# A change to a kernel

A Trainium2 kernel in raw Bass. Each change is traced through the code before it is run; then its result is given, and at the end why.

## The inputs

The reference program's inputs, by name, type and shape:

~~~text
L0_attn_x: float32 [4, 1024, 128]
L0_attn_Wq: float32 [2, 128, 128]
L0_attn_Wk: float32 [128, 128]
L0_attn_Wv: float32 [128, 128]
L0_attn_Wo: float32 [128, 256]
L0_ffn_wg1: float32 [128, 32]
L0_ffn_bg1: float32 [32]
L0_ffn_wg2: float32 [32, 40]
L0_ffn_bg2: float32 [40]
L0_ffn_We: float32 [20, 128, 128]
L0_ffn_be: float32 [20, 128]
L1_attn_W_in: float32 [384, 128]
L1_attn_W_out: float32 [128, 128]
L1_attn_ln_g: float32 [128]
L1_attn_ln_b: float32 [128]
L1_ffn_w1: float32 [4, 128, 512]
L1_ffn_b1: float32 [4, 512]
L1_ffn_w2: float32 [4, 512, 128]
L1_ffn_b2: float32 [4, 128]
L1_ffn_wr: float32 [128, 4]
L1_ffn_br: float32 [4]
L2_attn_q_w: float32 [128, 128]
L2_attn_q_b: float32 [128]
L2_attn_k_w: float32 [128, 128]
L2_attn_k_b: float32 [128]
L2_attn_v_w: float32 [128, 128]
L2_attn_v_b: float32 [128]
L2_attn_out_w: float32 [128, 128]
L2_attn_out_b: float32 [128]
L2_attn_rel_emb: float32 [32, 16]
L2_attn_grep_w: float32 [8, 8]
L2_attn_grep_b: float32 [8]
L2_attn_grep_a: float32 [16]
L2_ffn_w_q: float32 [2048, 128]
L2_ffn_keys: float32 [8, 32, 2, 128]
L2_ffn_expert_down: float32 [1024, 128]
L2_ffn_expert_up: float32 [1024, 128]
L2_ffn_norm_w: float32 [128]
L3_attn_A: float32 [64, 64]
L3_attn_Bm: float32 [128, 64]
L3_attn_W_imp: float32 [128, 64]
L3_attn_W_router: float32 [64, 128]
L3_attn_compress: float32 [64, 128, 128]
L3_attn_K: float32 [4096, 128]
L3_attn_V: float32 [4096, 128]
L3_ffn_gate_w: float32 [8, 128]
L3_ffn_expert_bias: float32 [8]
L3_ffn_w_up: float32 [8, 176, 128]
L3_ffn_w_down: float32 [8, 128, 176]
L3_ffn_shared_w_up: float32 [176, 128]
L3_ffn_shared_w_down: float32 [128, 176]
~~~

## The kernel

This version passes the check below. Parts that the changes do not touch are left out, as marked.

~~~python
from contextlib import ExitStack
import concourse.bass as bass
from concourse import mybir
import numpy as np
F32 = mybir.dt.float32
BF16 = mybir.dt.bfloat16
U32 = mybir.dt.uint32
ALU = mybir.AluOpType
ACT = mybir.ActivationFunctionType
AX = mybir.AxisListType
P = 128
B = 4
# ... lines 13 to 16 left out
PER_HALF = HALF // P
# ... lines 18 to 20 left out
        self.sem, self.per, self.unit, self.ahead = room.sem(name), per, unit, int(ahead)
# ... lines 22 to 62 left out
class Steps:
    def __init__(self, eng, sem):
        self.eng, self.sem, self.n = eng, sem, 0
    def do(self, instruction):
        self.n += 1
        return instruction.then_inc(self.sem, 1)
# ... lines 69 to 71 left out
    def link(self, instruction):
        self.do(instruction)
        self.settle()
# ... lines 75 to 90 left out
    def sb(self, name, shape, dtype=F32):
        return self.ctx.enter_context(self.nc.sbuf_tensor(f"{self.stage}_{name}", shape, dtype))
    def psum(self, name, shape, dtype=F32):
        return self.ctx.enter_context(self.nc.psum_tensor(f"{self.stage}_{name}", shape, dtype))
    def sem(self, name):
        sem = self.nc.alloc_semaphore(f"{self.stage}_{name}")
        self.sems.append(sem)
        return sem
# ... lines 99 to 106 left out
        self.c, self.at = c, {n: room.sb(n, list(c[n].shape)) for n in c}
# ... lines 108 to 141 left out
def rsqrt_on_pool(steps, pool, out, value, plus_eps, eps, power):
    steps.link(pool.tensor_tensor(plus_eps, value, eps, ALU.add))
    return pool.tensor_tensor(out, plus_eps, power, ALU.pow)
# ... lines 145 to 152 left out
def causal_attention_stage(nc, x_in, x_out, c, next_weights, next_x):
    HEADS = 2
    UNITS = TILES
    PAIRS = [(u + 2) // 2 for u in range(UNITS)]
    with ExitStack() as ctx:
# ... lines 158 to 164 left out
        power = m.sb("power", [P, 1]); eps = m.sb("eps", [P, 1])
# ... lines 166 to 178 left out
        plus_eps = m.sb("plus_eps", [P, 2]); rstd = m.sb("rstd", [P, 2])
# ... lines 180 to 183 left out
        consts = m.event("consts", 0, 16); tables_in = m.event("tables_in", 0, 16); built = m.sem("built"); passed = m.sem("passed")
# ... lines 185 to 197 left out
        moments_ready = m.event("moments_ready", UNITS)
        rstd_ready = m.event("rstd_ready", UNITS)
        y_ready = m.event("y_ready", 1)
# ... lines 201 to 206 left out
        def _(sp):
# ... lines 208 to 213 left out
            def next_batch(b, following):
# ... lines 215 to 218 left out
                sp.wait_ge(y_ready.sem, y_ready.value(b, 1))
# ... lines 220 to 231 left out
        def _(pool):
            steps = Steps(pool, pool_steps)
            pool.memset(power[:], -0.5).then_inc(built, 1)
            pool.memset(eps[:], LN_EPS).then_inc(built, 1)
            pool.wait_ge(consts.sem, 16 * len(loads))
            pool.tensor_copy(ident_b[:], ident[:]).then_inc(built, 1)
            pool.tensor_copy(mask_b[:], mask_f[:]).then_inc(built, 1)
            pool.wait_ge(built, 4)
            with pool.Fori(0, B) as b:
# ... lines 241 to 247 left out
                for u in range(UNITS):
                    s = u % 2
                    pool.wait_ge(moments_ready.sem, moments_ready.value(b, u + 1))
                    rsqrt_on_pool(steps, pool, rstd[:, s:s + 1], moments[:, s, 1:2],
                                                plus_eps[:, s:s + 1], eps[:], power[:]).then_inc(rstd_ready.sem, rstd_ready.unit)
                steps.restart()
        @block.scalar
        def _(act):
            with act.Fori(0, B) as b:
# ... lines 257 to 267 left out
                def exps(u):
                    s, keys = u % 2, (u + 1) * P
                    for h in range(HEADS):
                        act.wait_ge(maxed.sem, maxed.value(b, u * HEADS + h + 1))
                        act.activation(probs[:, s, h, 0:keys], scores[:, h, 0:keys], ACT.Exp,
                                                bias=neg_max[:, s, h:h + 1],
# ... lines 274 to 289 left out
        def _(dve):
            steps = Steps(dve, dve_steps)
            dve.wait_ge(tables_in.sem, 16 * len(tables))
            with dve.Fori(0, B) as b:
# ... lines 294 to 316 left out
                def residual(u):
# ... lines 318 to 328 left out
                    norm_stats(steps, dve, r[:, s:s + 1, :], stats[:, :, :], moments[:, s:s + 1, :]).then_inc(moments_ready.sem, moments_ready.unit)
# ... lines 330 to 352 left out
                normalise(UNITS - 1).then_inc(y_ready.sem, y_ready.unit)
                steps.restart()
        @block.tensor
        def _(pe):
            pe.wait_ge(consts.sem, 16 * len(loads))
            pe.wait_ge(built, 4)
# ... lines 359 to 432 left out
def gated_experts_and_linear_attention_stage(nc, x_in, x_out, fetched, first_x, c, next_weights, next_x):
# ... lines 434 to 446 left out
    with ExitStack() as ctx:
        m = Room(ctx, nc, "ml")
        wg1, bg1, wg2, we, be, ident = (fetched.at[n] for n in ("wg1", "bg1", "wg2", "we", "be", "ident"))
        power = m.sb("power", [P, 2 * TILES]); eps = m.sb("eps", [P, PER_HALF]); eps_l2 = m.sb("eps_l2", [P, 2 * TILES])
# ... lines 451 to 458 left out
        moments = m.sb("moments", [P, 2, 2]); plus_eps = m.sb("plus_eps", [P, 2])
        rstd = m.sb("rstd", [P, 2])
# ... lines 461 to 466 left out
        minus_mean = m.sb("minus_mean", [P, 2]); mid_offset = m.sb("mid_offset", [P, 2, 2]); minus_one = m.sb("minus_one", [P, 2])
# ... lines 468 to 480 left out
        built = m.sem("built"); consts = m.sem("consts")
# ... lines 482 to 487 left out
        moments_ready, rstd_ready, mid_ready = (m.sem(n) for n in ("moments_ready", "rstd_ready", "mid_ready"))
        mid_moments_ready, mid_offset_ready, xn_ready, doubled, kv_ready, inv_ready = (
            m.sem(n) for n in ("mid_moments_ready", "mid_offset_ready", "xn_ready", "doubled", "kv_ready", "inv_ready"))
        w_sum_ready, r2_ready, moments2_ready, rstd2_ready, y_ready = (
            m.sem(n) for n in ("w_sum_ready", "r2_ready", "moments2_ready", "rstd2_ready", "y_ready"))
# ... lines 493 to 495 left out
        def after(eng, sem, count):
            if count > 0:
                eng.wait_ge(sem, count)
# ... lines 499 to 559 left out
        def half_of(g):
            return slice(g * PER_HALF, (g + 1) * PER_HALF)
# ... lines 562 to 592 left out
        def _(sp):
            def load(b):
                if b > 1:
                    sp.wait_ge(V.free.sem, taken_from_V("bias", (b - 1) * PER_BATCH - 1))
                sp.dma_start(x[b % 2][:], x_in[b]).then_inc(x_loaded[b % 2], 16)
            def store(b, g):
                sp.wait_ge(y_ready, b * HALVES + g + 1)
                sp.dma_start(x_out[b][:, half_of(g), :], y[:, g]).then_inc(stored[g], 16)
# ... lines 601 to 613 left out
        def _(pool):
            steps = Steps(pool, pool_steps)
            pool.memset(power[:], -0.5).then_inc(built, 1)
            pool.memset(eps[:], LN_EPS).then_inc(built, 1)
            pool.memset(eps_l2[:], EPS_L2).then_inc(built, 1)
            pool.memset(minus_one[:], -1.0).then_inc(built, 1)
            pool.wait_ge(built, 5)
# ... lines 621 to 628 left out
            def root(w):
                pool.wait_ge(moments_ready, w + 1)
                rsqrt_on_pool(steps, pool, rstd[:], moments[:, :, 1], plus_eps[:], eps[:, 0:2], power[:, 0:2]).then_inc(rstd_ready, 1)
            def mid_root(w):
# ... lines 633 to 638 left out
                pool.tensor_tensor(mid_offset[:, w % 2], minus_mean[:], mid_rstd[:, w % 2], ALU.mult).then_inc(mid_offset_ready, 1)
            def lengths(b, part):
# ... lines 641 to 645 left out
                rsqrt_on_pool(steps, pool, inv[:, b % 2, :, tiles], norms[:, b % 2, :, tiles], plus_eps_l2[:].rearrange(wide, a=2)[:, :, tiles],
                              eps_l2[:].rearrange(wide, a=2)[:, :, tiles], power[:].rearrange(wide, a=2)[:, :, tiles]).then_inc(inv_ready, 1)
            def root2(b, g):
                pool.wait_ge(moments2_ready, b * HALVES + g + 1)
                rsqrt_on_pool(steps, pool, rstd2[:, g], moments2[:, g, :, 1], plus_eps2[:, g], eps[:], power[:, 0:PER_HALF]).then_inc(rstd2_ready, 1)
# ... lines 651 to 670 left out
        def _(act):
# ... lines 672 to 676 left out
            def take_hT(b, g):
                act.wait_ge(A.full.sem, A.to_take(0))
                bank = A.take()
                act.activation(hT[0:H, b % 2, g * HALF:(g + 1) * HALF], bank[0:H, :], ACT.Gelu, bias=bg1[:]).then_inc(A.free.sem, 1)
# ... lines 681 to 698 left out
            def normalise_mid(w):
                b = w // PER_BATCH
                act.wait_ge(mid_offset_ready, w + 1)
                for i, t in enumerate(tiles_of(w)[1]):
                    ins = act.activation(xn[:, w % 2, i, :], mid[:, b % 2, t, :], ACT.Identity,
                                         bias=mid_offset[:, w % 2, i:i + 1], scale=mid_rstd[:, w % 2, i:i + 1])
# ... lines 705 to 710 left out
            def take_xnT(w):
# ... lines 712 to 715 left out
                act.activation(xnT[:, w % 2, :], bank[:, 0:2 * P], ACT.Identity, bias=shift[:], scale=gain[:]).then_inc(A.free.sem, 1)
# ... lines 717 to 766 left out
        def _(dve):
            steps = Steps(dve, dve_steps)
            dve.memset(hT[H:H + 1, :, :], 1.0).then_inc(built, 1)
            def route(b):
# ... lines 771 to 778 left out
                steps.do(dve.tensor_tensor(chosen[:], logits[:], spread(best[:, :, 1], 2, E), ALU.is_ge))
            def gate(b):
                dve.wait_ge(exps_ready, b + 1)
                steps.link(dve.tensor_reduce(total[:], exps[:], AX.X, ALU.add))
                steps.do(dve.reciprocal(inv_total[:], total[:]))
# ... lines 784 to 795 left out
            def add_outs(w, n):
# ... lines 797 to 799 left out
                for e in range(n * PER_FILL, (n + 1) * PER_FILL):
                    at = e % PER_FILL * P
                    for i, t in enumerate(tiles):
# ... lines 803 to 807 left out
                        elif n == VECTOR_FILLS[0]:
                            dve.wait_ge(V.free.sem, taken_from_V("bias", w))
# ... lines 810 to 814 left out
            def close(w):
# ... lines 816 to 820 left out
                norm_stats(steps, dve, r[:, w % 2], stats[:], moments[:]).then_inc(moments_ready, 1)
            def normalise(w):
                b, tiles = tiles_of(w)
                dve.wait_ge(rstd_ready, w + 1)
                norm_apply(dve, mid[:, b % 2, pair_of(w), :], r[:, w % 2], moments[:], rstd[:]).then_inc(mid_ready, 1)
# ... lines 826 to 833 left out
            def close_out(b, g):
# ... lines 835 to 838 left out
                after(dve, y_ready, (b - 1) * HALVES + g + 1 if b else 0)
# ... lines 840 to 852 left out
            def normalise_out(b, g):
                dve.wait_ge(rstd2_ready, b * HALVES + g + 1)
                after(dve, stored[g], 16 * b)
                norm_apply(dve, y[:, g], r2[:, g], moments2[:, g], rstd2[:, g]).then_inc(y_ready, 1)
            route(0)
            gate(0)
            for w in range(SLOTS):
                b, k = divmod(w, PER_BATCH)
# ... lines 861 to 890 left out
        def _(pe):
# ... lines 892 to 910 left out
            def route(b):
                if b == 0:
                    pe.wait_ge(built, 5)
# ... lines 914 to 975 left out
            for w in range(SLOTS):
                b, k = divmod(w, PER_BATCH)
# ... lines 978 to 1002 left out
def experts_and_across_batches_stage(nc, x_in, x_out, fetched, first_x, c, next_weights, next_x, next_w_sim):
# ... lines 1004 to 1012 left out
    UNITS = TILES
    WORK = UNITS * CHUNKS
    with ExitStack() as ctx:
# ... lines 1016 to 1019 left out
        power = m.sb("power", [P, S]); eps = m.sb("eps", [P, S])
        gelu_b1 = m.sb("gelu_b1", [P, CHUNKS, E])
        idle = m.sb("idle", [E, P]); offset = m.sb("offset", [E, P]); idle_all = m.sb("idle_all", [P, P])
# ... lines 1023 to 1027 left out
        r = m.sb("r", [P, S, P]); stats = m.sb("stats", [P, S, 6]); moments = m.sb("moments", [P, S, 2])
        plus_eps = m.sb("plus_eps", [P, S]); rstd = m.sb("rstd", [P, S])
        y1 = m.sb("y1", [P, S, P])
        w = m.sb("w", [P, COLS]); qw = m.sb("qw", [P, P]); bias = m.sb("bias", [P, COLS]); qb = m.sb("qb", [P, P])
# ... lines 1032 to 1047 left out
        consts = m.sem("consts"); built = m.sem("built"); cleared = m.sem("cleared")
# ... lines 1049 to 1054 left out
        shifted_ready, exps_ready, gates_ready, began, moments_ready, rstd_ready, y1_ready = (
            m.sem(n) for n in ("shifted_ready", "exps_ready", "gates_ready", "began", "moments_ready", "rstd_ready", "y1_ready"))
        base_ready, gate_ready, biased_ready, exps2_ready, probs_ready, weighed, context_ready = (
            m.sem(n) for n in ("base_ready", "gate_ready", "biased_ready", "exps2_ready", "probs_ready", "weighed", "context_ready"))
        moments2_ready, rstd2_ready, y_ready, handed_on = (
            m.sem(n) for n in ("moments2_ready", "rstd2_ready", "y_ready", "handed_on"))
        dve_steps, pool_steps = m.sem("dve_steps"), m.sem("pool_steps")
        loads = [(w[:, 0:3 * P], c["w"]), (qw[:], c["qw"]), (bias[:, 0:3 * P], c["bias"]), (qb[:], c["qb"]),
# ... lines 1063 to 1066 left out
        def after(eng, sem, count):
            if count > 0:
                eng.wait_ge(sem, count)
# ... lines 1070 to 1108 left out
        def _(sp):
# ... lines 1110 to 1114 left out
            def store(t):
                sp.wait_ge(y_ready, t + 1)
# ... lines 1117 to 1129 left out
        def _(pool):
            steps = Steps(pool, pool_steps)
            pool.memset(power[:], -0.5).then_inc(built, 1)
            pool.memset(eps[:], LN_EPS).then_inc(built, 1)
            pool.wait_ge(built, 2)
            pool.wait_ge(consts, 16 * len(loads))
            def root1(t):
                pool.wait_ge(moments_ready, t + 1)
                rsqrt_on_pool(steps, pool, rstd[:], moments[:, :, 1], plus_eps[:], eps[:], power[:]).then_inc(rstd_ready, 1)
# ... lines 1139 to 1143 left out
            def root2(t):
                pool.wait_ge(moments2_ready, t + 1)
                rsqrt_on_pool(steps, pool, rstd2[:], moments2[:, :, 1], plus_eps2[:], eps[:], power[:]).then_inc(rstd2_ready, 1)
# ... lines 1147 to 1154 left out
            def hand_on(t):
                pool.wait_ge(y_ready, t + 1)
# ... lines 1157 to 1170 left out
        def _(act):
# ... lines 1172 to 1176 left out
            def take_hidden(t, n):
                act.wait_ge(A.full.sem, A.to_take(0))
                bank = A.take()
                act.activation(hT[:, (t * CHUNKS + n) % (LAG + 1), :], bank[:], ACT.Gelu, bias=b1[:, n:n + 1]).then_inc(A.free.sem, 1)
# ... lines 1181 to 1228 left out
        def _(dve):
            steps = Steps(dve, dve_steps)
            def route(t):
# ... lines 1232 to 1236 left out
                for s in range(S):
                    steps.do(dve.max(best[:, s, :], logits[:, s, :]))
                steps.settle()
                dve.tensor_tensor(shifted[:], logits[:, :, 0:E], spread(best[:, :, 0], 2, E), ALU.subtract).then_inc(shifted_ready, 1)
                steps.do(dve.tensor_tensor(chosen[:], logits[:, :, 0:E], spread(best[:, :, 1], 2, E), ALU.is_ge))
            def gates_of(t):
# ... lines 1243 to 1246 left out
                steps.link(dve.reciprocal(inv_chosen[:], sum_chosen[:]))
# ... lines 1248 to 1271 left out
            def close1(t):
                dve.wait_ge(O.free.sem, taken_from_O(t, E - 1))
                norm_stats(steps, dve, r[:], stats[:], moments[:]).then_inc(moments_ready, 1)
            def normalise1(t):
                dve.wait_ge(rstd_ready, t + 1)
                after(dve, base_ready, t)
                norm_apply(dve, y1[:], r[:], moments[:], rstd[:]).then_inc(y1_ready, 1)
            def add_qkv_bias(t):
                if t == 0:
                    dve.wait_ge(w_ready, 1)
                for s in range(S):
                    dve.wait_ge(V.full.sem, V.to_take(0))
                    bank = V.take()
                    dve.tensor_tensor(qkv[:, s, :], bank[:, 0:COLS], bias[:], ALU.add).then_inc(V.free.sem, 1)
            def score(t):
                dve.wait_ge(V.free.sem, taken_from_V("qkv", t, S - 1))
                after(dve, context_ready, t)
                for i in range(S):
                    steps.do(dve.tensor_tensor(product[:, i, :].rearrange("p (j n) -> p j n", j=S),
# ... lines 1291 to 1294 left out
            def bias_scores(t):
                dve.wait_ge(gate_ready, t + 1)
                steps.link(dve.tensor_scalar(gate[:], gate[:], 1.0, None, ALU.add))
                steps.do(dve.reciprocal(ga[:], gate[:, :, :, 0]))
                steps.link(dve.reciprocal(gb[:], gate[:, :, :, 1]))
# ... lines 1300 to 1309 left out
            def probabilities(t):
                dve.wait_ge(exps2_ready, t + 1)
                steps.link(dve.tensor_reduce(total[:], probs[:].rearrange("p i j h -> p i h j"), AX.X, ALU.add))
                steps.link(dve.reciprocal(inv[:], total[:]))
# ... lines 1314 to 1321 left out
            def close2(t):
# ... lines 1323 to 1325 left out
                after(dve, y_ready, t)
# ... lines 1327 to 1329 left out
            def normalise2(t):
# ... lines 1331 to 1333 left out
                norm_apply(dve, y[:, t % 2], r2[:], moments2[:], rstd2[:]).then_inc(y_ready, 1)
            def add_idle():
# ... lines 1336 to 1339 left out
                dve.tensor_tensor(offset[:], b2[:], idle[:], ALU.subtract).then_inc(idle_ready, 1)
# ... lines 1341 to 1345 left out
            def prepare_blocks():
# ... lines 1347 to 1349 left out
                steps.do(dve.tensor_scalar(w[:, 0:P], w[:, 0:P], SCALE, None, ALU.mult))
                steps.do(dve.tensor_scalar(bias[:, 0:P], bias[:, 0:P], SCALE, None, ALU.mult))
                steps.do(dve.tensor_reduce(grep_b2[:], grep_b[:].rearrange("p (a e) -> p a e", a=2), AX.X, ALU.add))
            def prepare_gates():
# ... lines 1354 to 1358 left out
                dve.tensor_scalar(bias[:, G0:COLS], bank[:, 0:2 * HEADS], SCALE, None, ALU.mult).then_inc(V.free.sem, 1)
                dve.wait_ge(V.free.sem, taken_from_V("gates_b"))
                steps.settle()
                gate_bias = bias[:, G0:COLS].rearrange("p (h a) -> p h a", a=2)
                dve.tensor_tensor(gate_bias, gate_bias, spread(grep_b2[:], 1, HEADS), ALU.add).then_inc(w_ready, 1)
            steps.do(dve.memset(ones[:], 1.0))
            steps.do(dve.memset(logits[:], -3e38))
            steps.do(dve.memset(gelu_b1[:], 0.0))
# ... lines 1367 to 1412 left out
        def _(pe):
# ... lines 1414 to 1435 left out
            def output(t, n):
                e, k = divmod(n, PER_EXPERT)
# ... lines 1438 to 1454 left out
            def offsets(t):
# ... lines 1456 to 1458 left out
                for s in range(S):
                    ins = pe.matmul(bank[:, s * P:(s + 1) * P], gT[:, t % 2, s * P:(s + 1) * P], offset[:], start=True, stop=True)
# ... lines 1461 to 1495 left out
            def similarities():
# ... lines 1497 to 1500 left out
                for n in range(2 * KEY_HEADS):
                    for upper in range(2):
                        first = place_of_keys(*divmod(n, 2), upper)
# ... lines 1504 to 1508 left out
            for t in range(UNITS + 2):
                for n in range(CHUNKS):
# ... lines 1511 to 1540 left out
                    if LAG <= done < WORK + LAG:
                        output(*divmod(done - LAG, CHUNKS))
def product_keys_stage(nc, x_in, x_out, fetched, first_x, w_sim, next_weights, next_x):
# ... lines 1544 to 1554 left out
    ALL = B * TILES
    GROUPS = B * HALVES
    PER_FILL = HEADS
    BUILT = [(t, h) for t in range(ALL) for h in range(HEADS)]
# ... lines 1559 to 1562 left out
    with ExitStack() as ctx:
        m = Room(ctx, nc, "pk")
        down, up, gain, ident, corners = (fetched.at[n] for n in ("down", "up", "gain", "ident", "corners"))
        power = m.sb("power", [P, TILES]); eps = m.sb("eps", [P, TILES])
# ... lines 1567 to 1571 left out
        plus_eps = m.sb("plus_eps", [P, PER_HALF]); plus_eps_rms = m.sb("plus_eps_rms", [P, TILES])
# ... lines 1573 to 1582 left out
        moments = m.sb("moments", [P, PER_HALF, 2]); rstd = m.sb("rstd", [P, PER_HALF])
# ... lines 1584 to 1588 left out
        built = m.sem("built"); laid = m.sem("laid")
# ... lines 1590 to 1596 left out
        moments_ready, rstd_ready, y_ready = (m.sem(n) for n in ("moments_ready", "rstd_ready", "y_ready"))
        dve_steps, pool_steps = m.sem("dve_steps"), m.sem("pool_steps")
        def after(eng, sem, count):
            if count > 0:
                eng.wait_ge(sem, count)
        def gelus_beside(t):
            if t == 0:
                return []
            g, k = divmod(t + PER_HALF - 1, PER_HALF)
            return [(g, k * PER_TILE + i) for i in range(PER_TILE)] if g < GROUPS else []
        def fills_of_A():
# ... lines 1608 to 1611 left out
            for t in range(ALL):
                beside = [("gelu", g, ch) for g, ch in gelus_beside(t)]
                if t + 2 < ALL:
# ... lines 1615 to 1619 left out
                if t + 2 < ALL:
# ... lines 1621 to 1629 left out
        def half_of(g):
            return slice(g % HALVES * PER_HALF, (g % HALVES + 1) * PER_HALF)
# ... lines 1632 to 1636 left out
        def _(sp):
# ... lines 1638 to 1640 left out
            def store(g):
                sp.wait_ge(y_ready, g + 1)
                sp.dma_start(x_out[g // HALVES][:, half_of(g), :], y[:, g % 2]).then_inc(stored[g % 2], 16)
            load(1)
            next_weights.load(sp)
            for g in range(GROUPS):
                if g % HALVES == 1 and g // HALVES + 2 < B:
                    load(g // HALVES + 2)
                if g == GROUPS - 1:
# ... lines 1650 to 1653 left out
            for g in range(2):
                sp.wait_ge(stored[g], 16 * GROUPS // 2)
        @block.gpsimd
        def _(pool):
            steps = Steps(pool, pool_steps)
            pool.memset(power[:], -0.5).then_inc(built, 1)
            pool.memset(eps[:], LN_EPS).then_inc(built, 1)
            pool.memset(eps_rms[:], EPS).then_inc(built, 1)
            pool.wait_ge(built, 3)
            def norm(b):
                pool.wait_ge(squared, b + 1)
                rsqrt_on_pool(steps, pool, inv[:], mean_sq[:], plus_eps_rms[:], eps_rms[:], power[:]).then_inc(inv_ready, 1)
            def rsqrt(g):
                pool.wait_ge(moments_ready, g + 1)
                rsqrt_on_pool(steps, pool, rstd[:], moments[:, :, 1], plus_eps[:], eps[:, 0:PER_HALF],
                              power[:, 0:PER_HALF]).then_inc(rstd_ready, 1)
# ... lines 1670 to 1676 left out
            rsqrt(GROUPS - 1)
        @block.scalar
        def _(act):
# ... lines 1680 to 1740 left out
            for t in range(ALL):
                b, at = divmod(t, TILES)
                chained = t + 2 < ALL
# ... lines 1744 to 1762 left out
        def _(dve):
# ... lines 1764 to 1770 left out
            def tops_of(t, heads):
                dve.wait_ge(A.free.sem, taken_from_A("sims", t, 0))
                for h in heads:
                    for s in range(2):
                        steps.do(dve.max(tops[:, h, s, :], keys_of(sims[:, t % KEPT], h, s)))
# ... lines 1776 to 1783 left out
            def pairs_of(t):
                steps.settle()
                steps.do(dve.tensor_reduce(largest[:], tops[:].rearrange("p h s k -> p h (s k)"), AX.X, ALU.max,
                                           apply_absolute_value=True))
                steps.do(dve.tensor_tensor(pairs[:], spread(tops[:, :, 0, :], 3, TOP),
                                           spread(tops[:, :, 1, :], 2, TOP), ALU.add))
            def best_of(t):
                steps.settle()
                for h in range(HEADS):
                    steps.do(dve.max(best[:, h, :], pairs[:, h].rearrange("p a b -> p (a b)")))
# ... lines 1794 to 1805 left out
            def weigh(t):
                g, at = divmod(t, PER_HALF)
# ... lines 1808 to 1811 left out
            def finish(g):
                dve.wait_ge(up_full, g + 1)
                after(dve, rstd_ready, g)
                dve.tensor_tensor(r[:], to_dve[:].rearrange("p (t d) -> p t d", d=P),
                                  x[g // HALVES % 2][:, half_of(g), :], ALU.add).then_inc(up_free, 1)
                dve.wait_ge(up_free, g + 1)
                norm_stats(steps, dve, r[:], stats[:], moments[:]).then_inc(moments_ready, 1)
            def normalise(g):
                dve.wait_ge(rstd_ready, g + 1)
                after(dve, stored[g % 2], 16 * (g // 2))
                norm_apply(dve, y[:, g % 2], r[:], moments[:], rstd[:]).then_inc(y_ready, 1)
# ... lines 1823 to 1830 left out
            for t in range(ALL):
                b, at = divmod(t, TILES)
                more = t + 1 < ALL
                for h in range(HEADS):
# ... lines 1835 to 1837 left out
                    if t + 2 < ALL:
# ... lines 1839 to 1862 left out
            weigh(ALL - 1)
            finish(GROUPS - 1)
            normalise(GROUPS - 1)
            steps.restart()
        @block.tensor
        def _(pe):
# ... lines 1869 to 1877 left out
            def score(t):
                b, at = divmod(t, TILES)
# ... lines 1880 to 1882 left out
            def transpose_parts(t, s):
                pe.wait_ge(low_ready, t + 1)
                bank = claim_A()
                for n in range(PER_FILL):
                    h, c = divmod(s * PER_FILL + n, FILLS)
# ... lines 1888 to 1892 left out
            def project_down(numbers):
                for g, ch in numbers:
                    b, half = divmod(g, HALVES)
# ... lines 1896 to 1922 left out
            def project_up(t):
                g, i = divmod(t, PER_HALF)
# ... lines 1925 to 1942 left out
            for t in range(ALL):
                b, at = divmod(t, TILES)
                chained = t + 2 < ALL
# ... lines 1946 to 1964 left out
            pe.wait_ge(weighed_ready, ALL)
            project_up(ALL - 1)
def top_keys_stage(nc, x_in, x_out, fetched, first_x, c, next_weights, next_x):
# ... lines 1968 to 1975 left out
    ALL = B * TILES
    GROUPS = B * HALVES
    KEPT = 4
    SLOTS = 8
# ... lines 1980 to 1985 stand in the diff
        m = Room(ctx, nc, "tk")
        bmT, a_first, aT_first, w_imp, router, ident = (fetched.at[n] for n in ("bmT", "a", "aT", "w_imp", "router", "ident"))
        powers = [m.sb(f"powers{i}", [STATE, n, STATE]) for i, n in enumerate(RADIX)]; power_T = m.sb("power_T", [STATE, STATE])
        inputs = m.sb("inputs", [P, FIRST, STATE])
# ... lines 1990 to 1997 stand in the diff
        state = m.sb("state", [STATE, B]); state_wide = m.sb("state_wide", [STATE, HALVES, P])
        importance = m.sb("importance", [P, B, TILES]); imp = m.sb("imp", [P, B, TILES])
        pref_max = m.sb("pref_max", [P, B, TILES]); pref_sum = m.sb("pref_sum", [P, B, TILES])
        imp_max = m.sb("imp_max", [P, B]); imp_wide = m.sb("imp_wide", [P, B, P]); imp_sum = m.sb("imp_sum", [P, B])
# ... lines 2002 to 2011 left out
        total = m.sb("total", [P, 2 * TILES]); inv = m.sb("inv", [P, KEPT_R])
        r = m.sb("r", [P, KEPT_R, P]); stats = m.sb("stats", [P, KEPT_R, 6])
        moments = m.sb("moments", [P, KEPT_R, 2]); rstd = m.sb("rstd", [P, KEPT_R]); offset = m.sb("offset", [P, KEPT_R])
# ... lines 2015 to 2019 left out
        big = m.event("big", 0, 16); built = m.sem("built")
# ... lines 2021 to 2029 left out
        router_ready, importance_full = m.sem("router_ready"), m.sem("importance_full")
        chain_full, chain_ready, exp_ready = m.sem("chain_full"), m.sem("chain_ready"), m.sem("exp_ready")
        squeeze_full, squeeze_ready = m.sem("squeeze_full"), m.sem("squeeze_ready")
        S = m.ring("S", score_banks, 0)
# ... lines 2034 to 2040 stand in the diff
        def made_by(step):
            l, m = STEPS[step]
            new = [(l, i) for i in range(m + 1, 2 * m + 1)]
            if 2 * m < RADIX[l]:
# ... lines 2045 to 2050 left out
        def after(eng, sem, count):
            if count > 0:
                eng.wait_ge(sem, count)
# ... lines 2054 to 2058 left out
        def half_of(g):
            return slice(g % HALVES * PER_HALF, (g % HALVES + 1) * PER_HALF)
        block = m.begin()
        @block.sync
        def _(sp):
# ... lines 2064 to 2068 left out
            def load(g):
                sp.wait_ge(r_ready, (g + 1 - HALVES) * PER_HALF)
                sp.dma_start(x[:, half_of(g)], x_in[g // HALVES][:, half_of(g), :]).then_inc(x_again[g % HALVES], 16)
            def store(g):
                sp.wait_ge(y_ready, (g + 1) * PER_HALF)
                sp.dma_start(x_out[g // HALVES][:, half_of(g), :], y[:, half_of(g), :]).then_inc(stored[g % HALVES], 16)
            for g in range(HALVES, GROUPS + HALVES):
                if g < GROUPS:
                    load(g)
                if g == GROUPS + 1:
                    for i in range(HALVES):
                        sp.wait_ge(stored[i], 16 * (B - 1))
                    sp.dma_start(next_x.x[:], x_out[0]).then_inc(next_x.arrived, 16)
                store(g - HALVES)
            for i in range(HALVES):
                sp.wait_ge(stored[i], 16 * B)
        @block.gpsimd
# ... lines 2086 to 2102 stand in the diff
                after(pool, mixed, t + 1 - SLOTS)
                for k in range(TOP):
# ... lines 2105 to 2116 stand in the diff
                for g in range(HALVES):
                    act.wait_ge(X.full.sem, X.to_take(0))
                    bank = X.take()
                    act.activation(xT[:, b, g * HALF:(g + 1) * HALF], bank[:], ACT.Copy).then_inc(X.free.sem, 1)
# ... lines 2121 to 2143 left out
            def weigh(t):
# ... lines 2145 to 2148 left out
                act.activation(weight[:, slot, :], best[:, slot, :], ACT.Exp, bias=minus[:, slot, :],
                               accum_out=total[:, t % (2 * TILES):t % (2 * TILES) + 1]).then_inc(weight_ready, 1)
            def scale(t):
                slot = t % SLOTS
                act.wait_ge(weight_ready, t + 1)
                act.wait_ge(gathered[slot], 16 * TOP * (t // SLOTS + 1))
                for k in range(TOP):
# ... lines 2156 to 2161 stand in the diff
                if at == 0:
                    act.wait_ge(offset_ready, g + 1)
                    after(act, stored[g % HALVES], 16 * (g // HALVES))
                act.activation(y[:, t % TILES, :], r[:, own, :], ACT.Identity, bias=offset[:, own:own + 1],
                               scale=rstd[:, own:own + 1]).then_inc(y_ready, 1)
            for t in range(ALL):
                for ch in range(CHUNKS):
                    if ch == CHUNKS // 2 and t >= MIX_LAG:
                        scale(t - MIX_LAG)
                    if ch == CHUNKS - 1 and t >= NORM_LAG:
                        normalise(t - NORM_LAG)
                    act.wait_ge(S.full.sem, S.to_take(0))
                    bank = S.take()
# ... lines 2175 to 2180 stand in the diff
                    keep_q(t)
            weigh(ALL - 1)
# ... lines 2183 to 2188 stand in the diff
            steps = Steps(dve, dve_steps)
            steps.do(dve.memset(neuron_pair[:], 0.0))
            for l in range(len(RADIX)):
                steps.do(dve.tensor_copy(powers[l][:, 0, :], ident[0:STATE, 0:STATE]))
            for h in range(2):
                steps.do(dve.tensor_copy(both[:, h, :], ident[0:NEURONS, 0:NEURONS]))
# ... lines 2195 to 2214 left out
            def keep_chunks(group):
                dve.wait_ge(fold_full, group + 1)
                dve.tensor_copy(chunk[:, 2 * group:2 * group + 2, :],
                                to_dve[2 + group][0:STATE, 0:2 * CHUNKS_OF].rearrange("s (b c) -> s b c", b=2)).then_inc(fold_ready, 1)
# ... lines 2219 to 2254 left out
            steps.link(dve.reciprocal(pref_sum[:], pref_sum[:]))
# ... lines 2256 to 2266 left out
            steps.do(dve.reciprocal(imp_sum[:], to_dve[1][:, 0:B]))
# ... lines 2268 to 2271 left out
            steps.do(dve.tensor_tensor(neuron_two[:], to_dve[3][:, 0:B], imp_sum[:], ALU.mult))
            steps.link(dve.tensor_tensor(neuron_sum[:], to_dve[3][:, B:2 * B], imp_sum[:], ALU.mult))
            steps.link(dve.tensor_scalar(neuron_sum[:], neuron_sum[:], 1e-8, None, ALU.add))
            steps.link(dve.reciprocal(neuron_sum[:], neuron_sum[:]))
# ... lines 2276 to 2296 left out
            def close(t):
                g, at = divmod(t, PER_HALF)
                own = t % KEPT_R
# ... lines 2300 to 2302 left out
                dve.wait_ge(weight_ready, t + 1)
                after(dve, y_ready, t + 1 - KEPT_R)
                steps.link(dve.reciprocal(inv[:, own:own + 1], total[:, t % (2 * TILES):t % (2 * TILES) + 1]))
                dve.scalar_tensor_tensor(r[:, own, :], mix_banks[t % len(mix_banks)][:, 0:P], inv[:, own:own + 1],
                                         x[:, t % TILES, :], ALU.mult, ALU.add).then_inc(r_ready, 1)
# ... lines 2308 to 2320 stand in the diff
            pe.wait_ge(fetched.arrived.sem, fetched.all_in)
            def turn(b):
                if b == 0:
                    pe.wait_ge(first_x.arrived, 16)
                else:
# ... lines 2326 to 2354 left out
            def sum_chunks(group):
                pe.wait_ge(inputs_ready, 2)
                pe.wait_ge(X.free.sem, X.free.value(0, (group + 1) * 2 * HALVES))
                moving = xT[:, 2 * group:2 * group + 2, :].rearrange("p b (c j) -> p b c j", j=FIRST)
                out = to_dve[2 + group][0:STATE, 0:2 * CHUNKS_OF].rearrange("s (b c) -> s b c", b=2)
# ... lines 2360 to 2411 left out
                    ins = pe.matmul(importance_bank[:, b * TILES + t:b * TILES + t + 1], xT[:, b, t * P:(t + 1) * P], h_proj[:, b:b + 1],
                                    start=True, stop=True)
            ins.then_inc(importance_full, 1)
            pe.wait_ge(chain_ready, 1)
            for b in range(B):
                ins = pe.transpose(to_dve[0][:, b * P:(b + 1) * P], imp_wide[:, b, :], ident[:])
            ins.then_inc(chain_full, 1)
            pe.wait_ge(built, 4)
            pe.wait_ge(chain_ready, 4)
            pe.matmul(to_dve[1][:, 0:B], ones[:], imp_sum[:], start=True, stop=True).then_inc(chain_full, 1)
            for b in range(B):
                for t in range(TILES):
                    ins = pe.matmul(to_dve[2][0:NEURONS, b:b + 1], pref[:, b, t, :], share[:, b, t:t + 1], start=t == 0, stop=t == TILES - 1)
            ins.then_inc(chain_full, 1)
            pe.wait_ge(chain_ready, 5)
# ... lines 2427 to 2453 left out
            def mix(t):
                slot = t % SLOTS
                pe.wait_ge(scaled, t + 1)
                after(pe, r_ready, t + 1 - len(mix_banks))
# ... lines 2458 to 2461 left out
            for t in range(ALL):
                b, at = divmod(t, TILES)
# ... lines 2464 to 2478 left out
            for t in range(ALL - MIX_LAG, ALL):
                mix(t)
        X.close(); L.close(); CA.close(); CD.close()
def routed_experts_stage(nc, x_in, x_out, fetched, first_x):
# ... lines 2483 to 2486 left out
    UNITS = HALVES * PAIRS
    ALL = B * UNITS
# ... lines 2489 to 2492 left out
    with ExitStack() as ctx:
        m = Room(ctx, nc, "moe3")
        gate, bias, up32, up_tail32, down32, down_tail32, shared_up, shared_down, shared_down_tail, lay32, ident = (
            fetched.at[n] for n in ("gate", "bias", "up", "up_tail", "down", "down_tail", "shared_up", "shared_down", "shared_down_tail", "lay", "ident"))
# ... lines 2497 to 2500 left out
        power = m.sb("power", [P, PER_HALF]); eps = m.sb("eps", [P, PER_HALF]); plus_eps = m.sb("plus_eps", [P, PER_HALF])
# ... lines 2502 to 2510 left out
        moments = m.sb("moments", [P, PER_HALF, 2]); rstd = m.sb("rstd", [P, PER_HALF])
# ... lines 2512 to 2518 left out
        built, cast = m.sem("built"), m.sem("cast")
# ... lines 2520 to 2526 left out
        moments_ready, rstd_ready, y_ready = (m.sem(n) for n in ("moments_ready", "rstd_ready", "y_ready"))
# ... lines 2528 to 2530 left out
        def after(eng, sem, count):
            if count > 0:
                eng.wait_ge(sem, count)
        def fills_of_A():
            fills = [("xT", 0, g) for g in range(HALVES)] + [("shared", 0, n) for n in range(SHARED)]
            for unit in range(ALL):
                b, u = divmod(unit, UNITS)
# ... lines 2538 to 2548 left out
        def half_of(g):
            return slice(g * PER_HALF, (g + 1) * PER_HALF)
# ... lines 2551 to 2554 left out
        def _(sp):
# ... lines 2556 to 2558 left out
            def store(b, g):
                sp.wait_ge(y_ready, b * HALVES + g + 1)
                sp.dma_start(x_out[b][:, half_of(g), :], y[:, g]).then_inc(stored[g], 16)
# ... lines 2562 to 2571 left out
        def _(pool):
            steps = Steps(pool, pool_steps)
            pool.memset(power[:], -0.5).then_inc(built, 1)
            pool.memset(eps[:], LN_EPS).then_inc(built, 1)
            pool.wait_ge(built, 2)
# ... lines 2577 to 2580 left out
            def root(b, g):
                pool.wait_ge(moments_ready, b * HALVES + g + 1)
                rsqrt_on_pool(steps, pool, rstd[:], moments[:, :, 1], plus_eps[:], eps[:], power[:]).then_inc(rstd_ready, 1)
            for n in range(SHARED):
                square_shared(0, n)
            for b in range(B):
                if b > 0:
                    root(b - 1, 1)
# ... lines 2589 to 2591 left out
                root(b, 0)
            root(B - 1, 1)
        @block.scalar
        def _(act):
# ... lines 2596 to 2633 left out
            for unit in range(ALL):
                b, u = divmod(unit, UNITS)
# ... lines 2636 to 2653 left out
        def _(dve):
# ... lines 2655 to 2658 left out
            def score_of(b):
                dve.wait_ge(expo_ready, b + 1)
                steps.link(dve.tensor_scalar(expo[:], expo[:], 1.0, None, ALU.add))
                steps.link(dve.reciprocal(score[:], expo[:]))
                steps.link(dve.tensor_tensor(biased[:], score[:], spread(bias[:], 1, TILES), ALU.add))
                for t in range(TILES):
                    steps.do(dve.max(best[:, t, :], biased[:, t, :]))
# ... lines 2666 to 2671 left out
            def scale(unit):
                b, u = divmod(unit, UNITS)
# ... lines 2674 to 2688 left out
            def finish(b, g):
                half = b * HALVES + g
                dve.wait_ge(turned_full, half + 1)
                after(dve, y_ready, half)
                dve.tensor_tensor(r[:], turned[:].rearrange("p (t d) -> p t d", d=P), x[b % 3][:, half_of(g), :],
                                  ALU.add).then_inc(turned_free, 1)
                dve.wait_ge(turned_free, half + 1)
                norm_stats(steps, dve, r[:], stats[:], moments[:]).then_inc(moments_ready, 1)
            def normalise(b, g):
                dve.wait_ge(rstd_ready, b * HALVES + g + 1)
                after(dve, stored[g], 16 * b)
                norm_apply(dve, y[:, g], r[:], moments[:], rstd[:]).then_inc(y_ready, 1)
# ... lines 2701 to 2703 left out
            for unit in range(ALL):
                b, u = divmod(unit, UNITS)
                more = b + 1 < B
                if unit + 1 < ALL:
# ... lines 2708 to 2726 left out
        def _(pe):
# ... lines 2728 to 2744 left out
            def shared_hidden(b, n):
                g, tail = divmod(n, 2)
# ... lines 2747 to 2761 left out
            def widen(unit):
                b, u = divmod(unit, UNITS)
                g, pair = divmod(u, PAIRS)
# ... lines 2765 to 2784 left out
            def project_down(unit):
                g, pair = divmod(unit % UNITS, PAIRS)
# ... lines 2787 to 2810 left out
            for unit in range(ALL):
                b, u = divmod(unit, UNITS)
                more = b + 1 < B
                if unit + 1 < ALL:
# ... lines 2815 to 2836 left out
            for unit in range(ALL - DOWN_LAG, ALL):
# ... lines 2838 to 2894 left out
def arrays_across_batches(i):
# ... lines 2896 to 2900 left out
    return {
        "w": np.concatenate([i["L2_attn_q_w"].T, i["L2_attn_k_w"].T, i["L2_attn_v_w"].T], axis=1),
        "qw": i["L2_attn_q_w"],
        "bias": row(np.concatenate([i["L2_attn_q_b"], i["L2_attn_k_b"], i["L2_attn_v_b"]])),
# ... lines 2905 to 2934 left out
def arrays_routed_experts(i):
# ... lines 2936 to 2944 left out
    return {
        "gate": i["L3_ffn_gate_w"].T, "bias": on_every_partition(i["L3_ffn_expert_bias"]),
# ... lines 2947 to 3003 left out
~~~

## The check

Each version is built for the chip and then run in the instruction-level simulator with its race detector on. The run must end, and the outputs must be finite and agree with the reference within bounds. A version can fail by a data race, a semaphore race, a deadlock, NaN or inf, wrong values, a read of memory that it has not written, or a refusal by the build. The simulator fills memory that was never written with NaN and refuses most reads of bytes that still belong to an earlier tile. The race detector takes semaphore waits and drains, with what follows from them, as order. Queue order serves between TensorE's matmuls and transposes, except in the row-tile case below; on another engine it does not order a compute instruction's write after an earlier compute instruction's read, whatever the distance. It also counts as data races, when nothing orders them, two engines on one PSUM bank and 32-partition quadrant, reads included; two matmuls from different row tiles of one tiling mode into one bank and quadrant; and two Pool instructions in which different Q7 cores both read or both write the same 16 partitions, the cores being counted from each operand's start partition. A wait on an engine's compute instruction covers its earlier compute instructions. Most reads of SBUF or PSUM bytes last written under another tensor's name are refused, padding included.

## Change 1, to the kernel above

~~~diff
--- before.py
+++ after.py
@@ -1980,6 +1980,7 @@
     MIX_LAG = 6
     CLOSE_LAG = 5
     NORM_LAG = 3 * PER_HALF + 2
+    ROOT_LAG = 2 * PER_HALF + 2
     KEPT_R = 2 * PER_HALF
     SQRT_WIDTH = float(P) ** 0.5
     with ExitStack() as ctx:
@@ -1990,8 +1991,7 @@
         h_proj = m.sb("h_proj", [P, B])
         keys = m.sb("keys", [P, KEYS])
         ones = m.sb("ones", [P, P])
-        power = m.sb("power", [P, PER_HALF]); eps = m.sb("eps", [P, PER_HALF]); plus_eps = m.sb("plus_eps", [P, PER_HALF])
-        minus_one = m.sb("minus_one", [P, PER_HALF]); minus_mean = m.sb("minus_mean", [P, PER_HALF])
+        eps = m.sb("eps", [P, 1]); deviation = m.sb("deviation", [P, KEPT_R])
         x = first_x.x; xT = m.sb("xT", [P, B, T])
         values = m.sb("values", [P, SLOTS, TOP, P])
         chunk = m.sb("chunk", [STATE, B, CHUNKS_OF]); block_sum = m.sb("block_sum", [STATE, B, LATER])
@@ -2034,7 +2034,8 @@
         best_ready, minus_ready, index_ready, weight_ready, scaled, mixed = (
             m.sem(n) for n in ("best_ready", "minus_ready", "index_ready", "weight_ready", "scaled", "mixed"))
         gathered = [m.sem(f"gathered{i}") for i in range(SLOTS)]
-        r_ready, moments_ready, offset_ready, y_ready = (m.sem(n) for n in ("r_ready", "moments_ready", "offset_ready", "y_ready"))
+        r_ready, moments_ready, deviation_ready, offset_ready, y_ready = (
+            m.sem(n) for n in ("r_ready", "moments_ready", "deviation_ready", "offset_ready", "y_ready"))
         dve_steps, pool_steps = m.sem("dve_steps"), m.sem("pool_steps")
         big_loads = [(compress, c["compress"]), (keys[:], c["keys"])]
         STEPS = [(l, m) for l, radix in enumerate(RADIX) for m in (1, 2, 4, 8) if m < radix]
@@ -2086,17 +2087,8 @@
         def _(pool):
             steps = Steps(pool, pool_steps)
             pool.memset(ones[:], 1.0).then_inc(built, 1)
-            pool.memset(power[:], -0.5).then_inc(built, 1)
             pool.memset(eps[:], LN_EPS).then_inc(built, 1)
-            pool.memset(minus_one[:], -1.0).then_inc(built, 1)
-            pool.wait_ge(built, 4)
-            def root(g):
-                group = half_of(g)
-                pool.wait_ge(moments_ready, (g + 1) * PER_HALF)
-                after(pool, offset_ready, g)
-                steps.do(pool.tensor_tensor(minus_mean[:], moments[:, group, 0], minus_one[:], ALU.mult))
-                steps.link(rsqrt_on_pool(steps, pool, rstd[:, group], moments[:, group, 1], plus_eps[:], eps[:], power[:]))
-                pool.tensor_tensor(offset[:, group], minus_mean[:], rstd[:, group], ALU.mult).then_inc(offset_ready, 1)
+            pool.wait_ge(built, 2)
             def gather(t):
                 slot = t % SLOTS
                 pool.wait_ge(index_ready, t + 1)
@@ -2105,12 +2097,8 @@
                     pool.indirect_dma_start(
                         out=values[:, slot, k, :], out_offset=None, in_=c["values"],
                         in_offset=bass.IndirectOffsetOnAxis(ap=index[slot][:, k:k + 1], axis=0)).then_inc(gathered[slot], 16)
-            for t in range(ALL + CLOSE_LAG):
-                if t < ALL:
-                    gather(t)
-                g, at = divmod(t - CLOSE_LAG, PER_HALF)
-                if g >= 0 and at == PER_HALF - 1:
-                    root(g)
+            for t in range(ALL):
+                gather(t)
         @block.scalar
         def _(act):
             def take_x(b):
@@ -2156,6 +2144,10 @@
                     last = act.activation(values[:, slot, k, :], values[:, slot, k, :], ACT.Copy,
                                           scale=weight[:, slot, k:k + 1])
                 last.then_inc(scaled, 1)
+            def deviate(g):
+                group = half_of(g)
+                act.wait_ge(moments_ready, (g + 1) * PER_HALF)
+                act.activation(deviation[:, group], moments[:, group, 1], ACT.Sqrt, bias=eps[:]).then_inc(deviation_ready, 1)
             def normalise(t):
                 g, at = divmod(t, PER_HALF)
                 own = t % KEPT_R
@@ -2175,6 +2167,8 @@
                     if ch == 0:
                         after(act, index_ready, t + 1 - KEPT)
                     act.activation(scores[:, t % KEPT, ch * WIDE:(ch + 1) * WIDE], bank[:], ACT.Copy).then_inc(S.free.sem, 1)
+                if t >= ROOT_LAG and (t - ROOT_LAG) % PER_HALF == 0:
+                    deviate((t - ROOT_LAG) // PER_HALF)
                 if t >= 1:
                     weigh(t - 1)
                 if 1 <= t < B:
@@ -2183,6 +2177,8 @@
             for t in range(ALL, ALL + NORM_LAG):
                 if t < ALL + MIX_LAG:
                     scale(t - MIX_LAG)
+                if t >= ROOT_LAG and (t - ROOT_LAG) % PER_HALF == 0 and (t - ROOT_LAG) // PER_HALF < GROUPS:
+                    deviate((t - ROOT_LAG) // PER_HALF)
                 normalise(t - NORM_LAG)
         @block.vector
         def _(dve):
@@ -2308,13 +2304,24 @@
                 dve.wait_ge(r_ready, t + 1)
                 steps.link(dve.bn_stats(stats[:, own, :], r[:, own, :]))
                 dve.bn_aggr(moments[:, own, :], stats[:, own, :]).then_inc(moments_ready, 1)
+            def offset_of(g):
+                group = half_of(g)
+                dve.wait_ge(deviation_ready, g + 1)
+                after(dve, y_ready, (g - 1) * PER_HALF)
+                steps.link(dve.reciprocal(rstd[:, group], deviation[:, group]))
+                dve.scalar_tensor_tensor(offset[:, group], moments[:, group, 0], -1.0, rstd[:, group],
+                                         ALU.mult, ALU.mult).then_inc(offset_ready, 1)
             for t in range(ALL + CLOSE_LAG):
                 if t < ALL:
                     select(t)
                 if t >= CLOSE_LAG:
                     close(t - CLOSE_LAG)
+                    g, at = divmod(t - CLOSE_LAG, PER_HALF)
+                    if at == 1 and g >= 1:
+                        offset_of(g - 1)
                 if t % TILES == TILES - 1:
                     steps.restart()
+            offset_of(GROUPS - 1)
             steps.restart()
         @block.tensor
         def _(pe):
~~~

### Trace

1. The hunks in order.
   - A new constant `ROOT_LAG = 2 * PER_HALF + 2`.
   - `power`, `plus_eps`, `minus_one` and `minus_mean` go. `eps` becomes [P, 1], and `deviation` [P, KEPT_R] is new.
   - A semaphore `deviation_ready` is added.
   - Pool: two memsets and their `built` increments go, the wait becomes `built` 2, `root` goes, and the loop is `for t in range(ALL): gather(t)`.
   - Scalar: `deviate(g)` reads `moments` and `eps` and writes `deviation`.
   - Scalar main loop and tail: calls of `deviate`.
   - Vector: `offset_of(g)` writes `rstd` and `offset`, increments `offset_ready`, and is called in the loop and once after it.

2. Removed names. Do any printed lines of this stage still use `power`, `minus_one`, `minus_mean` or `plus_eps`? The only printed users in this stage were `root` and the memsets, all removed. Other stages declare their own `power`. This closes on the printed lines.

3. `deviation` and the lag schedule, with sizes inferred. `HALF` is PER_HALF * P, and a half fits one 512-column bank if PER_HALF is 4. Then TILES = 8, ALL = 32, GROUPS = 8, KEPT_R = 8, ROOT_LAG = 10 and NORM_LAG = 14.
   - In the main loop `deviate` runs at t = 10, 14, ..., 30, for g = 0 to 5.
   - In the tail it runs at t = 34 and 38, for g = 6 and 7. At t = 42 the quotient is 8 and the test `< GROUPS` stops it. That makes eight increments.
   - `offset_of(g - 1)` runs on Vector when t - 5 = 4g + 1, so t = 10, ..., 34 give groups 0 to 6, and the call after the loop gives 7. That makes eight increments of `offset_ready`.
   The counts agree.

4. Can Scalar and Vector wait on each other there?
   - First trip: `deviate(0)` at Scalar t = 10 waits `moments_ready` 4, set by `close(3)` at Vector t = 8. `offset_of(0)` at Vector t = 10 waits `deviation_ready` 1. `normalise(0)` at Scalar t = 14 waits `offset_ready` 1. No cycle.
   - Middle, g = 3: `deviate(3)` at t = 22 needs moments 16, from `close(15)` at Vector t = 20. `close(15)` waits `y_ready` 8, which comes from `normalise(7)` at Scalar t = 21, before `deviate(3)`.
   - End: `close(31)` at Vector t = 36 waits `y_ready` 24, from `normalise(23)` at Scalar t = 37. `normalise(23)` needs `offset_ready` 6, which came at Vector t = 30. `deviate(7)` at t = 38 follows, then `offset_of(7)`, then `normalise(28)` at t = 42.
   No cycle among these.

5. Overwrites of the reused slots. `offset_of(g)` writes half g % 2 of `rstd` and `offset` after `after(dve, y_ready, (g - 1) * PER_HALF)`. That count means groups up to g - 2, the last users of that half, are normalised. `deviate(g + 2)` writes over `deviation` at Scalar t = 4g + 18, after `normalise(4g)` at t = 4g + 14 waited `offset_ready` g + 1, which follows the reciprocal that read it. `moments` of a slot is rewritten by `close` after `y_ready` t + 1 - KEPT_R, which lies behind both `deviate` and `offset_of` of the old group. Closed.

6. Operand legality. `ACT.Sqrt` with `bias=eps[:]` takes a [P, 1] SBUF operand. The Trainium skill's ScalarE page gives out = func(scale * in + bias), so this yields sqrt(var + eps), and the reciprocal yields the old power of -0.5. `scalar_tensor_tensor` computes mean * -1.0 * rstd on SBUF operands of [P, 4]. The same-engine read of `rstd` after the reciprocal is held by `steps.link`, which settles. Closed.

7. Who orders the `eps` memset on Pool before Scalar's `bias=eps[:]`? `deviate` waits only `moments_ready`. That is ordered through `mix`, which waits `scaled`, and `scaled` follows `gathered`, whose DMAs Pool issues after `pool.wait_ge(built, 2)`. The wait covers both memsets. Closed by `act.wait_ge(gathered[slot], ...)` in `scale`, which Scalar itself runs earlier.

8. The increments of `built`. Before, four Pool memsets (`ones`, `power`, `eps`, `minus_one`) made 4, and Pool waited 4. After, `ones` and `eps` make 2, and Pool waits 2. Who else waits on `built` in this stage? The tensor block of `top_keys_stage`, just before the sum over `ones`, still has:
   `pe.wait_ge(built, 4)`
   `pe.wait_ge(chain_ready, 4)`
   `pe.matmul(to_dve[1][:, 0:B], ones[:], imp_sum[:], start=True, stop=True).then_inc(chain_full, 1)`
   It stands after `def top_keys_stage` and before `def routed_experts_stage`, so `built` is this stage's `m.sem("built")`. No hunk touches it: the last hunk ends at `def _(pe):`.

9. Could an unprinted increment fill the gap? The old Pool block made exactly the 4 it waited for. A further increment from elsewhere, with nothing to order it after that wait or after the four memsets, could have let Pool's wait of 4 pass before one of its own memsets was done. No printed line of this stage increments `built` apart from the memsets, and the diff adds none. The value therefore stays at 2.

10. The consequence. Tensor stops at `built` 4 with the value 2. The matmul that sums `imp_sum` is never issued, so its `chain_full` increment never comes. Vector's `steps.do(dve.reciprocal(imp_sum[:], to_dve[1][:, 0:B]))` reads that matmul's output and cannot get its input. The loop over tiles on Tensor comes later in the same program, so the S banks that Scalar waits for in `act.wait_ge(S.full.sem, S.to_take(0))` are not filled. No `index_ready` follows, and Pool's `gather(0)` waits for ever. Sync waits for `r_ready` and `y_ready`.

11. Does something fail before that point? The new `deviate` and `offset_of` need `moments_ready`, which is behind the stalled Tensor loop, so they never run. Pool's two memsets write separate tensors. No earlier race is visible in the changed lines.

12. Weighing. The lags, slot reuse and operands of the new path hold up. The one certain fault is the wait of 4 on a semaphore that now ends at 2, met on every schedule before any new computation. The forecast is a hang at Tensor's `pe.wait_ge(built, 4)`.

Verdict before the run: it deadlocks (chance of passing: 3 in 100).

### Result

The version deadlocked.

~~~text
DeadlockException: Deadlock detected!
simulate(): machine quiescent with 19 timeline(s) still parked — deadlock:
  core 0 I-18697: parked on SemWait { wait: SyncWait { sync_type: semaphore, id: 151, ant_name: Some("tk_r_ready"), wait_mode: sem_ge_imm, wait_value: Some(4), wait_reg: None }, receive_overhead_ns: 0 }
  core 0 I-18736: parked on SemWait { wait: SyncWait { sync_type: semaphore, id: 139, ant_name: Some("tk_index_ready"), wait_mode: sem_ge_imm, wait_value: Some(1), wait_reg: None }, receive_overhead_ns: 8 }
  core 0 I-19589: parked on SemWait { wait: SyncWait { sync_type: semaphore, id: 118, ant_name: Some("tk_CA_full"), wait_mode: sem_ge_imm, wait_value: Some(1), wait_reg: None }, receive_overhead_ns: 8 }
[cut]
~~~

## Trying a fix

Steps 8 to 10 found this fault. The parked waits on `tk_r_ready` 4, `tk_index_ready` 1 and `tk_CA_full` 1 are its followers; the list is cut before any line for `built`. The tensor block's `pe.wait_ge(built, 4)` has to ask for 2, the count both memsets give.

~~~diff
--- before.py
+++ after.py
@@ -2424,5 +2424,5 @@
                 ins = pe.transpose(to_dve[0][:, b * P:(b + 1) * P], imp_wide[:, b, :], ident[:])
             ins.then_inc(chain_full, 1)
-            pe.wait_ge(built, 4)
+            pe.wait_ge(built, 2)
             pe.wait_ge(chain_ready, 4)
             pe.matmul(to_dve[1][:, 0:B], ones[:], imp_sum[:], start=True, stop=True).then_inc(chain_full, 1)
~~~

The wait of 2 is met by the memsets of `ones` and `eps`, and it still covers `ones` before the matmul reads it, so the chain and the tile loop can start. The new path now runs for the first time: its lags, the reuse of `deviation`, `rstd` and `offset`, and the order of `eps` before Scalar's Sqrt rest on waits traced in steps 4 to 7. A left-out waiter on `built` or a race in that path is the remaining risk. Chance of passing: 82 in 100.

The patched version passed the check.

The run confirms that lowering this one wait removes the deadlock; the patched version was not run on a chip. It cures the fault: the wait still covers both memsets, so `ones` is written before the matmul reads it, and it gives up nothing of the change. That no left-out line waits for more on `built` is borne out by the pass. The run did not test the order of `eps` apart from the rest.

## Why change 1 failed

The rule comes from the code: a `wait_ge` above the sum of all increments never passes. Before the change, the memsets of `ones`, `power`, `eps` and `minus_one` each raised `built` by 1, and those four increments met Tensor's wait as well as Pool's.

A chip would be harmed too: the Trainium skill's page on debugging hangs lists an unsatisfiable set of semaphore waits as a cause of hangs (not run).

The trace in hindsight. Steps 8 to 10 decided it, and they hold. Step 3 took PER_HALF as 4 as an illustration; the parked wait on `tk_r_ready` with value 4 fits, since Sync's first `load` waits for one PER_HALF when g equals HALVES. Step 9 spoke of printed lines and could not see the left-out ones; the deadlock with a wait of 4 and the pass with 2 support it. The wait on `tk_CA_full` is not named in the trace, and its engine is not printed. Steps 4 to 7, on the lags, slot reuse, operands and `eps`, are supported by the patched version, which keeps that code and passes.

To carry over. When a change removes instructions that increment a shared semaphore, list every wait on that semaphore in the stage, on all engines, and recount each against the increments left.
